# Linear attention followed by a routed and shared expert feed-forward layer

A Trainium2 kernel in raw Bass, and a series of changes to it. Each change is traced through the code, then its result is given.

The kernel runs eight batches of 1024 tokens through linear attention, a shared expert and a top-two router over eight experts. Each engine has its own instruction stream: PE does matmuls and transposes, ACT the table functions and copies, DVE normalisation, routing and element work, SP plain DMAs, and Pool the indirect scatters into `slots_dram` and `routed_dram`. A software pipeline runs the front of batch `f` beside the back of batch `f - 1`; a second phase then runs 136 units of 128 gathered rows, with four row buffers and two banks each of `bank_t`, `bank_g` and `bank_h`. A last phase combines the two routed rows of each token with the kept values. Semaphores order the engines against each other, with absolute counts derived from the batch or unit number, and DVE orders its own steps through `dve`, whose count is tracked in `base[0]` and `n[0]`.

## The inputs

The reference program's inputs, by name, type and shape:

~~~text
L0_attn_x: float32 [8, 1024, 128]
L0_attn_W_qkv: float32 [128, 384]
L0_attn_b_qkv: float32 [384]
L0_attn_W_proj: float32 [128, 128]
L0_attn_b_proj: float32 [128]
L0_ffn_ln_scale: float32 [128]
L0_ffn_ln_bias: float32 [128]
L0_ffn_gate_w: float32 [8, 128]
L0_ffn_Wg: float32 [8, 128, 256]
L0_ffn_Wu: float32 [8, 128, 256]
L0_ffn_Wd: float32 [8, 256, 128]
L0_ffn_sWg: float32 [128, 256]
L0_ffn_sWu: float32 [128, 256]
L0_ffn_sWd: float32 [256, 128]
~~~

## The kernel

This version passes the check below. Parts that the changes do not touch are left out, as marked.

~~~python
import concourse.bass as bass
from concourse import mybir
from contextlib import ExitStack
P = 128
E = 128
B, S = 8, 1024
NT = S // P
HEADS, D = 16, 8
INTER = 256
IC = INTER // P
NE = 8
TOK = B * S
CAP = TOK + P
ROW = E + 2
UNITS = 2 * TOK // P + NE
SLOTS = NE * CAP + NE * P
PADS = 2 * (NE * P + NE * P)
QU = 4
LN_EPS = 1e-5
EPS = 1e-5
SHIFT = 17
DVE_PAIR = 152
DVE_C = 32
KEEP = 2 * NT * E + 3 * NT
def program(nc, x, w_qkv, b_qkv, w_proj, b_proj, ln_scale, ln_bias, gate_w, wg, wu, wd, swg, swu, swd, out):
    f32, bf16, i32 = mybir.dt.float32, mybir.dt.bfloat16, mybir.dt.int32
    ALU, ACT, AX = mybir.AluOpType, mybir.ActivationFunctionType, mybir.AxisListType
# ... lines 28 to 30 left out
    slots_dram = nc.dram_tensor("slots_dram", (SLOTS, ROW), f32, kind="Internal").ap()
    routed_dram = nc.dram_tensor("routed_dram", (2 * TOK + PADS, E), f32, kind="Internal").ap()
    routed_v = routed_dram[0:2 * TOK, :].rearrange("(b p t) f -> b p (t f)", b=B, p=P)
    keep_dram = nc.dram_tensor("keep_dram", (B, P, KEEP), f32, kind="Internal").ap()
    ctx = ExitStack()
    with ctx:
        def sb(name, shape, dt=f32):
            return ctx.enter_context(nc.sbuf_tensor(name, shape, dt))
        def pb(name):
            return ctx.enter_context(nc.psum_tensor(name, [P, 512], f32))
        def sem(name):
            return ctx.enter_context(nc.semaphore(name))
# ... lines 43 to 118 left out
        slot_f = sb("slot_f", [P, 2 * NT])
        act_g = sb("act_g", [P, 2, INTER])
        hid = sb("hid", [P, 2, INTER])
        hidT = sb("hidT", [P, 2, INTER])
        xb = [sb(f"xb{i}", [P, ROW]) for i in range(QU)]
        xbT = sb("xbT", [P, 2, P])
        yb = [sb(f"yb{i}", [P, E]) for i in range(QU)]
        yi = [sb(f"yi{i}", [P, 1], i32) for i in range(QU)]
# ... lines 127 to 144 left out
        shift = sb("shift", [P, NT])
        bank_t = [pb("bank_t0"), pb("bank_t1")]
        bank_p = [pb("bank_p0"), pb("bank_p1")]
        bank_g = [pb("bank_g0"), pb("bank_g1")]
        bank_h = [pb("bank_h0"), pb("bank_h1")]
        w_loaded, sw_loaded, ew_loaded = sem("w_loaded"), sem("sw_loaded"), sem("ew_loaded")
        x_loaded = [sem("x_loaded0"), sem("x_loaded1")]
        consts = sem("consts")
        spare_in = sem("spare_in")
        setup = sem("setup")
        setup_ps = sem("setup_ps")
        attn_ps, xnT_ps, q_ps, kv_ps, sum_ps = sem("attn_ps"), sem("xnT_ps"), sem("q_ps"), sem("kv_ps"), sem("sum_ps")
        uT_ps, logit_ps, rank_ps = sem("uT_ps"), sem("logit_ps"), sem("rank_ps")
        gu_ps, ht_ps, y_ps, xbT_ps = sem("gu_ps"), sem("ht_ps"), sem("y_ps"), sem("xbT_ps")
        cnt_ps = sem("cnt_ps")
        xnT_sb, q_exp, kv_exp, uT_sb, r_done = sem("xnT_sb"), sem("q_exp"), sem("kv_exp"), sem("uT_sb"), sem("r_done")
        silu, ht_sb, y_sb = sem("silu"), sem("ht_sb"), sem("y_sb")
        out_add = sem("out_add")
        dve = sem("dve")
        dve_passed, pool_passed = sem("dve_passed"), sem("pool_passed")
        att_sb, pq_sb, pk_sb, kvm_sb, xn_sb, u_sb = sem("att_sb"), sem("pq_sb"), sem("pk_sb"), sem("kvm_sb"), sem("xn_sb"), sem("u_sb")
        x1_done = sem("x1_done")
        r_ready, oh_ready, slots_ready, keep_ready = sem("r_ready"), sem("oh_ready"), sem("slots_ready"), sem("keep_ready")
        hid_sb, xbT_sb, yi_sb = sem("hid_sb"), sem("xbT_sb"), sem("yi_sb")
        pads_ready, table_ready = sem("pads_ready"), sem("table_ready")
        res_ready = sem("res_ready")
        scattered = [sem("scattered0"), sem("scattered1")]
        kept = [sem("kept0"), sem("kept1")]
        pads_in = sem("pads_in")
        xb_in = [sem(f"xb_in{i}") for i in range(QU)]
        y_out = [sem(f"y_out{i}") for i in range(QU)]
        c_in = [sem("c_in0"), sem("c_in1")]
        stored = [sem("stored0"), sem("stored1")]
        def of(b, n, k=0):
            return b * n + k
        def is_int(b):
            return isinstance(b, int)
        def schedule(eng, step, back):
            step(1, 1)
            with eng.Fori(0, (B - 2) // 2) as j:
                step(j * 2 + 2, 0)
                step(j * 2 + 3, 1)
            back(B - 1, 1)
        block = ctx.enter_context(nc.Block())
        @block.sync
        def _(sp):
            sp.dma_start(xin[0][:, :, :], x_v[0, :, :]).then_inc(x_loaded[0], 16)
            sp.dma_start(wqkv[:, :], w_qkv).then_inc(w_loaded, 16)
            for i in range(3):
                sp.dma_start(bias3[i:i + 1, :], b_qkv.rearrange("(a n) -> a n", a=1)).then_inc(w_loaded, 16)
            sp.dma_start(gate_t[:, :], gate_w.rearrange("e f -> f e"), allow_slow_non_contiguous=True).then_inc(w_loaded, 16)
            sp.dma_start(ln_sc[:, :], ln_scale.rearrange("(f a) -> f a", a=1)).then_inc(w_loaded, 16)
            sp.dma_start(ln_bi[:, :], ln_bias.rearrange("(f a) -> f a", a=1)).then_inc(w_loaded, 16)
            sp.dma_start(xin[1][:, :, :], x_v[1, :, :]).then_inc(x_loaded[1], 16)
            sp.dma_start(swgu[:, 0:INTER], swg).then_inc(sw_loaded, 16)
            sp.dma_start(swgu[:, INTER:2 * INTER], swu).then_inc(sw_loaded, 16)
            sp.dma_start(swdn[:, :].rearrange("p (c n) -> p c n", c=IC), swd.rearrange("(c p) n -> p c n", p=P)).then_inc(sw_loaded, 16)
            sp.dma_start(wgu[:, :, 0:INTER], wg.rearrange("e p n -> p e n")).then_inc(ew_loaded, 16)
            sp.dma_start(wgu[:, :, INTER:2 * INTER], wu.rearrange("e p n -> p e n")).then_inc(ew_loaded, 16)
            for e in range(NE):
                sp.dma_start(wdn[:, e, :].rearrange("p (c n) -> p c n", c=IC), wd[e, :, :].rearrange("(c p) n -> p c n", p=P)).then_inc(ew_loaded, 16)
            sp.wait_ge(consts, 1)
            sp.dma_start(slots_dram[NE * CAP:SLOTS, :].rearrange("(p e) n -> p (e n)", p=P),
                         spare_rows[:, :, :].rearrange("p e n -> p (e n)")).then_inc(spare_in, 16)
            def store(k, par):
                sp.wait_ge(keep_ready, of(k, 1, 1))
                sp.wait_ge(y_sb, of(k, NT, NT))
                sp.dma_start(keep_dram[ds(k, 1), :, :].rearrange("b p n -> (b p) n"), keep[par][:, :]).then_inc(kept[par], 16)
            def step(f, par):
                if not is_int(f) or f < B - 1:
                    sp.wait_ge(x1_done, f)
                    sp.dma_start(xin[1 - par][:, :, :], x_v[ds(f + 1, 1), :, :].rearrange("b p (t n) -> (b p) t n", t=NT)).then_inc(x_loaded[1 - par], 16)
                store(f - 1, 1 - par)
            step(1, 1)
            with sp.Fori(0, (B - 4) // 2) as j:
                step(j * 2 + 2, 0)
                step(j * 2 + 3, 1)
            step(B - 2, 0)
            step(B - 1, 1)
            store(B - 1, 1)
            sp.wait_ge(table_ready, 1)
            sp.wait_ge(pads_in, 16 * NE)
            sp.wait_ge(spare_in, 16)
            for i in range(2):
                sp.wait_ge(scattered[i], 16 * 2 * NT * (B // 2))
            def load_unit(n, i):
                row = sp.value_load(unit_row[0:1, ds(n, 1)], min_val=0, max_val=SLOTS - P)
                sp.dma_start(xb[i][:, :], slots_dram[ds(row, P), :]).then_inc(xb_in[i], 16)
            for i in range(QU):
                load_unit(i, i)
            with sp.Fori(1, UNITS // QU) as j:
                for i in range(QU):
                    sp.wait_ge(xbT_ps, of(j, QU, i - QU + 1))
                    sp.wait_ge(yi_sb, of(j, QU, i - QU + 1))
                    load_unit(j * QU + i, i)
# ... lines 240 to 243 left out
            def load_c(b, par):
                sp.dma_start(keep[par][:, :], keep_dram[ds(b, 1), :, :].rearrange("b p n -> (b p) n")).then_inc(c_in[par], 16)
                sp.dma_start(yin[par][:, :, :, :].rearrange("p t k n -> p (t k n)"), routed_v[ds(b, 1), :, :].rearrange("b p n -> (b p) n")).then_inc(c_in[par], 16)
            def store_c(b, par):
                sp.wait_ge(out_add, of(b, NT, NT))
                sp.dma_start(out_v[ds(b, 1), :, :].rearrange("b p n -> (b p) n"), res[par][:, :, :].rearrange("p t n -> p (t n)")).then_inc(stored[par], 16)
            load_c(0, 0)
            load_c(1, 1)
            with sp.Fori(0, (B - 2) // 2) as j:
                for i in range(2):
                    store_c(j * 2 + i, i)
# ... lines 255 to 257 left out
            for i in range(2):
                sp.wait_ge(stored[i], 16 * (B // 2))
        @block.gpsimd
        def _(pool):
            g = nc.gpsimd
            n = [0]
            def link(ins):
                n[0] += 1
                ins.then_inc(setup, 1)
            link(g.memset(ident[:, :], 0.0))
            link(g.memset(ones[:, :], 1.0))
            link(g.memset(ones_bf[:, :], 1.0))
# ... lines 270 to 276 left out
            link(g.memset(total_bf[:, :], 0.0))
            link(g.iota(rank_of[:, :], [[-1, NE]], base=NE, channel_multiplier=0, allow_small_or_imprecise_dtypes=True))
            for e in range(NE):
                link(g.memset(region[:, e:e + 1], float(e * CAP)))
            link(g.iota(tok2[:, :].rearrange("p (b t) -> p b t", b=B), [[2 * S, B], [2, NT]], base=0, channel_multiplier=2 * NT, allow_small_or_imprecise_dtypes=True))
            link(g.iota(unit_no[:, :], [[1, UNITS]], base=0, channel_multiplier=0, allow_small_or_imprecise_dtypes=True))
            link(g.iota(part_no[:, :], [[0, NE]], base=0, channel_multiplier=1, allow_small_or_imprecise_dtypes=True))
            pool.wait_ge(setup, n[0])
            link(g.affine_select(out=ident[:, :], in_=ident[:, :], compare_op=ALU.not_equal, fill=1.0, base=0, pattern=[[-1, P]], channel_multiplier=1))
            link(g.affine_select(out=tri[:, :], in_=tri[:, :], compare_op=ALU.is_gt, fill=0.0, base=0, pattern=[[1, P]], channel_multiplier=-1))
            link(g.affine_select(out=lower8[:, :, :], in_=lower8[:, :, :], compare_op=ALU.is_ge, fill=0.0, base=0, pattern=[[1, NE], [-1, NE]], channel_multiplier=0))
            link(g.affine_select(out=head_mask[:, :], in_=head_mask[:, :], compare_op=ALU.is_ge, fill=0.0, base=0, pattern=[[-D, HEADS]], channel_multiplier=1))
            link(g.iota(pad_rows[:, :, E:E + 1], [[2 * P, NE], [0, 1]], base=2 * TOK, channel_multiplier=2, allow_small_or_imprecise_dtypes=True))
            link(g.iota(spare_rows[:, :, E:E + 1], [[2, NE], [0, 1]], base=2 * TOK + 2 * NE * P, channel_multiplier=2 * NE, allow_small_or_imprecise_dtypes=True))
            pool.wait_ge(setup, n[0])
            g.affine_select(out=head_mask[:, :], in_=head_mask[:, :], compare_op=ALU.is_ge, fill=0.0, base=D - 1, pattern=[[D, HEADS]], channel_multiplier=-1).then_inc(consts, 1)
            def scatter(k, par):
                pool.wait_ge(slots_ready, of(k, 1, 1))
                pool.sem_inc(pool_passed, 1)
                for t in range(NT):
                    for c in range(2):
                        g.indirect_dma_start(slots_dram, bass.IndirectOffsetOnAxis(ap=slot_i[par][:, c * NT + t:c * NT + t + 1], axis=0),
                                             u_row[par][:, t, :], None).then_inc(scattered[par], 16)
            scatter(0, 0)
            with pool.Fori(0, (B - 2) // 2) as j:
                scatter(j * 2 + 1, 1)
                scatter(j * 2 + 2, 0)
            scatter(B - 1, 1)
            pool.wait_ge(pads_ready, 1)
            for e in range(NE):
                g.indirect_dma_start(slots_dram, bass.IndirectOffsetOnAxis(ap=pad_i[:, e:e + 1], axis=0), pad_rows[:, e, :], None).then_inc(pads_in, 16)
            def scatter_y(n_, i):
                pool.wait_ge(y_sb, n_ + TOK // P + 1)
                pool.wait_ge(yi_sb, n_ + 1)
                pool.sem_inc(pool_passed, 1)
                g.indirect_dma_start(routed_dram, bass.IndirectOffsetOnAxis(ap=yi[i][:, 0:1], axis=0), yb[i][:, :], None).then_inc(y_out[i], 16)
            with pool.Fori(0, UNITS // QU) as j:
                for i in range(QU):
                    scatter_y(j * QU + i, i)
        @block.tensor
        def _(pe):
            mm = nc.tensor.matmul
            pe.wait_ge(consts, 1)
            pe.wait_ge(setup_ps, 1)
            mm(bank_h[0][:, 0:NE], ones[:, :], gate_s[:, :], start=True, stop=True)
            mm(bank_h[0][:, NE:2 * NE], ln_bi_w[:, :], gate_t[:, :], start=True, stop=True).then_inc(setup_ps, 1)
            def attn(k):
                pe.wait_ge(kvm_sb, of(k, 1, 1))
                pe.wait_ge(pq_sb, of(k, 2, 2))
                for i in range(4):
                    if i < 2:
                        pe.wait_ge(pk_sb, of(k, 4, 4))
                    else:
                        pe.wait_ge(att_sb, of(k, 4, i - 1))
                    for h in range(2):
                        t = 2 * i + h
                        last = mm(bank_p[i % 2][:, 256 * h:256 * h + E + HEADS], pqT[:, t * P:(t + 1) * P], kvm[:, :], start=True, stop=True)
                    last.then_inc(attn_ps, 1)
            def front(f):
                pe.wait_ge(xn_sb, of(f, 1, 1))
                for i in range(2):
                    if is_int(f) and f < 2:
                        if f == 1:
                            pe.wait_ge(kvm_sb, 1)
# ... lines 341 to 345 left out
                    for t in range(4 * i, 4 * i + 4):
                        last = nc.tensor.transpose(bank_t[i][:, (t % 4) * P:(t % 4 + 1) * P], xn[:, t, :], ident[:, :])
                    last.then_inc(xnT_ps, 1)
                for i in range(2):
                    pe.wait_ge(xnT_sb, of(f, 2, i + 1))
                    if not is_int(f) or f > 0:
                        pe.wait_ge(att_sb, of(f, 4, i - 1))
                    mm(bank_p[i][:, :], bias_bf[:, 0:E], ones_bf[:, :], start=True, stop=False)
# ... lines 354 to 370 left out
            def gate_up(n_, i, xT, w):
                if not is_int(n_) or n_ >= 2:
                    pe.wait_ge(hid_sb, n_ - 1)
                mm(bank_g[i][:, :], xT, w, start=True, stop=True).then_inc(gu_ps, 1)
            def hid_t(n_, i):
                pe.wait_ge(hid_sb, n_ + 1)
                if not is_int(n_) or n_ >= 2:
                    pe.wait_ge(ht_sb, n_ - 1)
                for c in range(IC):
                    last = nc.tensor.transpose(bank_h[i][:, c * P:(c + 1) * P], hid[:, i, c * P:(c + 1) * P], ident[:, :])
                last.then_inc(ht_ps, 1)
            def down(n_, i, w):
                pe.wait_ge(ht_sb, n_ + 1)
                if not is_int(n_) or n_ >= 2:
                    pe.wait_ge(y_sb, n_ - 1)
                for c in range(IC):
                    last = mm(bank_h[i][:, INTER:INTER + E], hidT[:, i, c * P:(c + 1) * P], w(c), start=c == 0, stop=c == IC - 1)
                last.then_inc(y_ps, 1)
            def back(k, par):
                for i in range(2):
                    pe.wait_ge(u_sb, of(k, 2, i + 1))
                    if not is_int(k) or k < B - 1:
                        if i == 0:
                            pe.wait_ge(kvm_sb, of(k, 1, 2))
                        else:
                            pe.wait_ge(xnT_sb, of(k, 2, 4))
                    else:
                        if i == 1:
                            pe.wait_ge(slots_ready, k)
                    for t in range(4 * i, 4 * i + 4):
                        last = nc.tensor.transpose(bank_t[i][:, (t % 4) * P:(t % 4 + 1) * P], u_row[par][:, t, 0:E], ident[:, :])
                    last.then_inc(uT_ps, 1)
                pe.wait_ge(uT_sb, of(k, 2, 2))
                for t in range(NT):
                    last = mm(bank_t[1][:, t * NE:(t + 1) * NE], uT[:, t * P:(t + 1) * P], gate_c[:, :], start=True, stop=True)
                last.then_inc(logit_ps, 1)
                for t in range(NT + 2):
                    n_ = k * NT + t
                    if t < NT:
                        gate_up(n_, t % 2, uT[:, t * P:(t + 1) * P], swgu[:, :])
                    if t >= 2:
                        down(n_ - 2, t % 2, lambda c: swdn[:, c * E:(c + 1) * E])
                    if 1 <= t <= NT:
                        hid_t(n_ - 1, (t - 1) % 2)
                    if t == 4:
                        pe.wait_ge(oh_ready, of(k, 1, 1))
                        o = bank_t[1]
                        oh = oh_bf[:, :, :].rearrange("p t e -> p (t e)")
                        mm(o[:, 64:128], tri[:, :], oh, start=True, stop=False)
                        for s in range(1, NT):
                            mm(o[:, 64 + s * NE:128], ones_bf[:, 0:P], oh[:, 0:(NT - s) * NE], start=False, stop=False)
                        mm(o[:, 64:128], ones_bf[:, 0:P], total_bf[:, :].unsqueeze(1).to_broadcast([P, NT, NE]), start=False, stop=True).then_inc(rank_ps, 1)
            def step(f, par):
                attn(f - 1)
                front(f)
                back(f - 1, 1 - par)
            def last_back(k, par):
                attn(k)
                back(k, par)
# ... lines 430 to 432 left out
            pe.wait_ge(sw_loaded, 16 * 3)
            schedule(pe, step, last_back)
            pe.wait_ge(oh_ready, B + 1)
            mm(bank_t[0][:, 0:NE], ones_bf[:, 0:P], total_bf[:, :], start=True, stop=True).then_inc(cnt_ps, 1)
            N0 = TOK // P
            pe.wait_ge(ew_loaded, 16 * (2 + NE))
            pe.wait_ge(table_ready, 1)
            def unit(j, i, first, final):
                n_ = j * QU + i
                e = pe.value_load(unit_e[0:1, ds(n_, 1)], min_val=0, max_val=NE - 1)
                pe.wait_ge(xbT_sb, n_ + 1)
                pe.wait_ge(hid_sb, n_ + N0 - 1)
                mm(bank_g[i % 2][:, :], xbT[:, i % 2, :], wgu[:, ds(e, 1), :].rearrange("p e n -> p (e n)"), start=True, stop=True).then_inc(gu_ps, 1)
                if not (final and i == QU - 1):
                    nx = (i + 1) % QU
                    pe.wait_ge(xb_in[nx], (j + (i + 1) // QU) * 16 + 16)
                    if not first or i >= 1:
                        pe.wait_ge(xbT_sb, n_)
                    nc.tensor.transpose(bank_t[nx % 2][:, 0:E], xb[nx][:, 0:E], ident[:, :]).then_inc(xbT_ps, 1)
                if not first or i >= 2:
                    routed_down(n_ - 2, i % 2)
                if not first or i >= 1:
                    hid_t(n_ + N0 - 1, (i + 1) % 2)
            def routed_down(n_, i):
                e = pe.value_load(unit_e[0:1, ds(n_, 1)], min_val=0, max_val=NE - 1)
                down(n_ + N0, i, lambda c: wdn[:, ds(e, 1), c * E:(c + 1) * E].rearrange("p e n -> p (e n)"))
            pe.wait_ge(xb_in[0], 16)
            nc.tensor.transpose(bank_t[0][:, 0:E], xb[0][:, 0:E], ident[:, :]).then_inc(xbT_ps, 1)
            NJ = UNITS // QU
            for i in range(QU):
                unit(0, i, True, False)
            with pe.Fori(1, NJ - 1) as j:
                for i in range(QU):
                    unit(j, i, False, False)
            for i in range(QU):
                unit(NJ - 1, i, False, True)
            routed_down(UNITS - 2, UNITS % 2)
            hid_t(UNITS - 1 + N0, (UNITS - 1) % 2)
            routed_down(UNITS - 1, (UNITS - 1) % 2)
        @block.scalar
        def _(act):
            A = nc.scalar.activation
            def front(f):
                for i in range(2):
                    act.wait_ge(xnT_ps, of(f, 2, i + 1))
                    A(xnT[:, i * 512:(i + 1) * 512], bank_t[i][:, :], ACT.Copy).then_inc(xnT_sb, 1)
                for i in range(2):
                    act.wait_ge(q_ps, of(f, 2, i + 1))
                    A(q_e[:, i, :], bank_p[i][:, :], ACT.Exp, bias=minus1[:, 0:1]).then_inc(q_exp, 1)
                for i in range(4):
                    act.wait_ge(kv_ps, of(f, 4, i + 1))
                    o = bank_p[i % 2][:, :].rearrange("p (h n) -> p h n", h=2)
                    A(v1[:, 2 * i:2 * i + 2, 0:E], o[:, :, E:2 * E], ACT.Copy)
                    A(k_e[:, i % 2, :, :], o[:, :, 0:E], ACT.Exp, bias=minus1[:, 0:1]).then_inc(kv_exp, 1)
            def silu_of(n_, i):
                act.wait_ge(gu_ps, n_ + 1)
                A(act_g[:, i, :], bank_g[i][:, 0:INTER], ACT.Silu).then_inc(silu, 1)
            def ht_of(n_, i):
                act.wait_ge(ht_ps, n_ + 1)
                A(hidT[:, i, :], bank_h[i][:, 0:INTER], ACT.Copy).then_inc(ht_sb, 1)
            def back(k, par):
                for i in range(2):
                    act.wait_ge(uT_ps, of(k, 2, i + 1))
                    A(uT[:, i * 512:(i + 1) * 512], bank_t[i][:, :], ACT.Copy).then_inc(uT_sb, 1)
                for t in range(NT + 2):
                    n_ = k * NT + t
                    if t < NT:
                        silu_of(n_, t % 2)
                    if t >= 2:
                        act.wait_ge(y_ps, n_ - 1)
                        A(keep[par][:, (NT + t - 2) * E:(NT + t - 1) * E], bank_h[t % 2][:, INTER:INTER + E], ACT.Copy).then_inc(y_sb, 1)
                    if 1 <= t <= NT:
                        ht_of(n_ - 1, (t - 1) % 2)
                act.wait_ge(r_ready, of(k, 1, 1))
                A(r_exp[:, :, :], r_in[:, :, :], ACT.Exp).then_inc(r_done, 1)
            def step(f, par):
                front(f)
                back(f - 1, 1 - par)
# ... lines 511 to 514 left out
            def unit(j, i, first):
                n_ = j * QU + i
                silu_of(n_ + N0, i % 2)
                if not first or i >= 2:
                    y_of(n_ - 2, (i - 2) % QU, j, first)
                if not first or i >= 1:
                    ht_of(n_ + N0 - 1, (i - 1) % 2)
            def y_of(n_, i, j, first):
                act.wait_ge(y_ps, n_ + N0 + 1)
                if not first:
                    act.wait_ge(y_out[i], (j - (1 if i >= 2 else 0)) * 16)
                A(yb[i][:, :], bank_h[i % 2][:, INTER:INTER + E], ACT.Copy).then_inc(y_sb, 1)
            for i in range(QU):
                unit(0, i, True)
            for i in range(QU):
# ... lines 530 to 532 left out
                ht_of(n_ + N0 - 1, (i - 1) % 2)
            with act.Fori(2, UNITS // QU) as j:
                for i in range(QU):
                    unit(j, i, False)
# ... lines 537 to 539 left out
            def final(b, par):
                for t in range(NT):
                    act.wait_ge(res_ready, of(b, NT, t + 1))
                    A(res[par][:, t, :], res[par][:, t, :], ACT.Identity, bias=shift[:, t:t + 1]).then_inc(out_add, 1)
            with act.Fori(0, B // 2) as j:
                final(j * 2, 0)
                final(j * 2 + 1, 1)
        @block.vector
        def _(dv):
            v = nc.vector
            base, n = [0], [0]
            def inc(ins):
                n[0] += 1
                ins.then_inc(dve, 1)
                return n[0]
            def wait(k=None):
                dv.wait_ge(dve, base[0] + (n[0] if k is None else k))
            def link(ins):
                inc(ins)
                wait()
            def rsqrt(dst, var, w, filler=()):
                it = iter(filler)
                def go(ins):
                    k = inc(ins)
                    for fn in it:
                        fn()
                        break
                    wait(k)
                go(v.tensor_scalar(dst.bitcast(i32), var.bitcast(i32), -0.5, float(0x5f3759df), ALU.mult, ALU.add))
                t = nt_[:, 0:w]
                for _ in range(3):
                    go(v.tensor_tensor(t, dst, dst, ALU.mult))
                    go(v.scalar_tensor_tensor(out=t, in0=t, scalar=-0.5, in1=var, op0=ALU.mult, op1=ALU.mult))
                    go(v.scalar_tensor_tensor(out=dst, in0=t, scalar=1.5, in1=dst, op0=ALU.add, op1=ALU.mult))
                for fn in it:
                    fn()
            def stats(src, st):
                for t in range(NT):
                    last = v.bn_stats(st[:, t, :], src(t))
                link(last)
            def aggr(st, mv):
                dv.sem_inc(dve_passed, 1)
                for t in range(NT):
                    last = v.bn_aggr(mv[:, t, :], st[:, t, :])
                link(last)
            minus_one = v.memset(minus1[:, :], -1.0)
            inc(minus_one)
            link(v.memset(bias_acc[:, :], 0.0))
            link(v.memset(bias_bf[:, :], 0.0))
            dv.wait_ge(consts, 1)
            dv.wait_ge(w_loaded, 16 * 7)
            link(v.tensor_scalar(bias3[0:3, 0:2 * E], bias3[0:3, 0:2 * E], 1.0, None, ALU.add))
            for i in range(3):
                link(v.tensor_copy(bias_part[0:3, :], bias3[0:3, :]))
                link(v.scalar_tensor_tensor(out=bias_acc[0:3, :], in0=bias_part[0:3, :], scalar=ident[0:3, i:i + 1], in1=bias_acc[0:3, :], op0=ALU.mult, op1=ALU.add))
                if i < 2:
                    link(v.tensor_tensor(bias3[0:3, :], bias3[0:3, :], bias_part[0:3, :], ALU.subtract))
# ... lines 597 to 599 left out
            dv.wait_ge(setup_ps, 2)
            v.tensor_copy(gate_b[:, :], bank_h[0][:, NE:2 * NE])
            v.scalar_tensor_tensor(out=gate_c[:, :], in0=bank_h[0][:, 0:NE], scalar=-1.0 / E, in1=gate_s[:, :], op0=ALU.mult, op1=ALU.add).then_inc(setup_ps, 1)
            def ln1(f, par, combined):
                xt = xin[par]
                dv.wait_ge(x_loaded[par], (f - par) * 8 + 16)
                stats(lambda t: xt[:, t, :], st_1)
                aggr(st_1, mv_1)
                link(v.tensor_scalar(ve[:, NT:2 * NT], mv_1[:, :, 1], LN_EPS, None, ALU.add))
                if not combined:
                    rsqrt(r_41[:, NT:2 * NT], ve[:, NT:2 * NT], NT)
            def xn_of(t, par, last=False):
                ins = v.tensor_scalar(xn[:, t, :], xin[par][:, t, :], mv_1[:, t, 0:1], r_41[:, NT + t:NT + t + 1], ALU.subtract, ALU.mult)
                if last:
                    ins.then_inc(xn_sb, 1)
            def phi_q(f, i):
                dv.wait_ge(q_exp, of(f, 2, i + 1))
                v.scalar_tensor_tensor(out=pqT[:, i * 512:(i + 1) * 512], in0=q_e[:, i, :], scalar=1.0, in1=bank_p[i][:, :],
                                       op0=ALU.min, op1=ALU.max).then_inc(pq_sb, 1)
            def phi_k(f, i):
                dv.wait_ge(kv_exp, of(f, 4, i + 1))
                v.scalar_tensor_tensor(out=pk[:, 2 * i:2 * i + 2, :], in0=k_e[:, i % 2, :, :], scalar=1.0,
                                       in1=bank_p[i % 2][:, :].rearrange("p (h n) -> p h n", h=2)[:, :, 0:E],
                                       op0=ALU.min, op1=ALU.max).then_inc(pk_sb, 1)
            def kv_mask(f):
                dv.wait_ge(sum_ps, of(f, 1, 1))
                v.tensor_tensor(kvm[:, 0:E].rearrange("p (h m) -> p h m", m=D), bank_t[0][:, 0:E].rearrange("p (h m) -> p h m", m=D),
                                head_mask[:, :].unsqueeze(2).to_broadcast([P, HEADS, D]), ALU.mult)
                v.tensor_scalar(kvm[:, E:E + HEADS], head_mask[:, :], bank_t[0][:, E:E + 1], None, ALU.mult).then_inc(kvm_sb, 1)
            def back(k, par, f):
                kp = keep[par]
# ... lines 631 to 681 left out
                def bc(a):
                    return a.unsqueeze(2).to_broadcast([P, NT, NE])
                def per_e(a):
                    return a.unsqueeze(1).to_broadcast([P, NT, NE])
                def lk(ins):
                    k_ = inc(ins)
                    count[0] += 1
                    if count[0] % 3 == 0:
                        for fn in units:
                            fn()
                            break
                    wait(k_)
# ... lines 694 to 715 left out
            def kept_at(k, par):
                return (k - par) * 8
            def scattered_at(k, par):
                return (k - par) * (8 * 2 * NT)
            def hidden(n_, i):
                dv.wait_ge(silu, n_ + 1)
                v.tensor_tensor(hid[:, i, :], act_g[:, i, :], bank_g[i][:, INTER:2 * INTER], ALU.mult).then_inc(hid_sb, 1)
            def back_end(k, par, rest):
                kp = keep[par]
                done = NT - len(rest)
                while done < 5:
                    rest.pop(0)()
                    done += 1
                dv.wait_ge(oh_ready, of(k, 1, 1))
                link(v.tensor_reduce(total_new[:, :], oh_bf[:, :, :].rearrange("p t e -> p e t"), AX.X, ALU.add))
                dv.wait_ge(rank_ps, of(k, 1, 1))
                inc(v.tensor_tensor(total[:, :], total[:, :], total_new[:, :], ALU.add))
                link(v.tensor_tensor(pos[:, :, :], bank_t[1][:, 64:128].rearrange("p (t e) -> p t e", e=NE), region[:, :].unsqueeze(1).to_broadcast([P, NT, NE]), ALU.add))
                inc(v.tensor_copy(total_bf[:, :], total[:, :]))
                inc(v.tensor_tensor(oh1[:, :, :], oh1[:, :, :], pos[:, :, :], ALU.mult))
                link(v.tensor_tensor(oh2[:, :, :], oh2[:, :, :], pos[:, :, :], ALU.mult))
                inc(v.tensor_reduce(slot_f[:, 0:NT], oh1[:, :, :], AX.X, ALU.add))
                link(v.tensor_reduce(slot_f[:, NT:2 * NT], oh2[:, :, :], AX.X, ALU.add))
                v.tensor_copy(slot_i[par][:, :], slot_f[:, :]).then_inc(slots_ready, 1)
                for fn in rest:
                    fn()
                dv.wait_ge(r_done, of(k, 1, 1))
                link(v.tensor_reduce(esum[:, :], r_exp[:, :, 0:NE], AX.X, ALU.add))
                link(v.scalar_tensor_tensor(out=den[:, :], in0=esum[:, :], scalar=EPS, in1=r_exp[:, :, NE], op0=ALU.mult, op1=ALU.add))
                link(v.tensor_scalar(den[:, :], den[:, :], 1.0, None, ALU.add))
                w0 = 2 * NT * E + NT
                link(v.reciprocal(kp[:, w0:w0 + NT], den[:, :]))
                v.tensor_tensor(kp[:, w0 + NT:w0 + 2 * NT], kp[:, w0:w0 + NT], r_exp[:, :, NE], ALU.mult).then_inc(keep_ready, 1)
            def step(f, par):
                back_end(f - 1, 1 - par, back(f - 1, 1 - par, f))
            ln1(0, 0, False)
            for t in range(NT):
                xn_of(t, 0, t == NT - 1)
            phi_q(0, 0)
            phi_q(0, 1)
            for i in range(4):
                phi_k(0, i)
            kv_mask(0)
            dv.wait_ge(xnT_ps, 2)
            ln1(1, 1, False)
            for t in range(NT):
                xn_of(t, 1, t == NT - 1)
            step(1, 1)
            start = base[0] + n[0]
            PAIR = DVE_PAIR
            LOOPS = (B - 4) // 2
            with dv.Fori(0, LOOPS) as j:
                base[0], n[0] = j * PAIR + start, 0
                step(j * 2 + 2, 0)
                step(j * 2 + 3, 1)
                assert n[0] == PAIR, f"DVE_PAIR = {n[0]}"
            base[0], n[0] = start + LOOPS * PAIR, 0
            step(B - 2, 0)
            step(B - 1, 1)
            back_end(B - 1, 1, back(B - 1, 1, None))
            dv.wait_ge(slots_ready, B)
            v.tensor_copy(total_bf[:, :], total[:, :]).then_inc(oh_ready, 1)
            dv.wait_ge(cnt_ps, 1)
            link(v.tensor_copy(cnt[:, :], bank_t[0][:, 0:NE]))
            inc(v.tensor_tensor(pad_f[:, :], cnt[:, :], region[:, :], ALU.add))
            link(v.tensor_scalar(tl_i[:, :], cnt[:, :], float(P - 1), None, ALU.add))
            inc(v.tensor_tensor(pad_f[:, :], pad_f[:, :], part_no[:, :], ALU.add))
            link(v.tensor_scalar(tl_s[:, :], tl_i[:, :], 7, None, ALU.arith_shift_right))
            v.tensor_copy(pad_i[:, :], pad_f[:, :]).then_inc(pads_ready, 1)
            link(v.tensor_copy(tl[:, :], tl_s[:, :]))
# ... lines 786 to 790 left out
            link(v.tensor_tensor(past[:, :, :], past[:, :, :], gain[:, :].unsqueeze(1).to_broadcast([P, UNITS, NE]), ALU.mult))
            link(v.tensor_reduce(pk_sum[:, :], past[:, :, :], AX.X, ALU.add))
            link(v.scalar_tensor_tensor(out=pk_i[:, :], in0=unit_no[:, :], scalar=float(P), in1=pk_sum[:, :], op0=ALU.mult, op1=ALU.add))
            inc(v.tensor_scalar(unit_row[:, :], pk_i[:, :], (1 << SHIFT) - 1, None, ALU.bitwise_and))
            link(v.tensor_scalar(unit_w[:, :], pk_i[:, :], SHIFT, None, ALU.arith_shift_right))
            inc(v.tensor_copy(unit_ef[:, :], unit_w[:, :]))
            v.tensor_scalar(unit_e[:, :], unit_w[:, :], float(NE - 1), None, ALU.min).then_inc(table_ready, 1)
            wait()
            N0 = TOK // P
            def x_copy(j, i, first):
                n_ = j * QU + i
                dv.wait_ge(xbT_ps, n_ + 1)
                v.tensor_copy(xbT[:, i % 2, :], bank_t[i % 2][:, 0:E]).then_inc(xbT_sb, 1)
                if not first:
                    dv.wait_ge(y_out[i], j * 16)
                v.tensor_scalar(yi[i][:, :], xb[i][:, E + 1:E + 2], unit_ef[:, ds(n_, 1)], xb[i][:, E:E + 1], ALU.not_equal, ALU.add).then_inc(yi_sb, 1)
            dv.wait_ge(xb_in[0], 16)
            x_copy(0, 0, True)
            for i in range(1, QU):
                x_copy(0, i, True)
                hidden(N0 + i - 1, (i - 1) % 2)
            with dv.Fori(1, UNITS // QU) as j:
                for i in range(QU):
                    x_copy(j, i, False)
                    hidden(j * QU + (i + N0 - 1), (i - 1) % 2)
            hidden(UNITS - 1 + N0, (UNITS - 1) % 2)
            def combine(b, par):
                kp = keep[par]
                w0 = 2 * NT * E + NT
                y = yin[par]
                dv.wait_ge(c_in[par], (b - par) * 16 + 32)
                for t in range(NT):
                    last = v.scalar_tensor_tensor(out=y[:, t, 0, :], in0=y[:, t, 0, :], scalar=kp[:, w0 + t:w0 + t + 1], in1=kp[:, (NT + t) * E:(NT + t + 1) * E], op0=ALU.mult, op1=ALU.add)
                link(last)
                for t in range(NT):
                    last = v.scalar_tensor_tensor(out=y[:, t, 0, :], in0=y[:, t, 1, :], scalar=kp[:, w0 + NT + t:w0 + NT + t + 1], in1=y[:, t, 0, :], op0=ALU.mult, op1=ALU.add)
                link(last)
                stats(lambda t: y[:, t, 0, :], st_a)
                aggr(st_a, mv_a)
                link(v.tensor_scalar(ve[:, 0:NT], mv_a[:, :, 1], LN_EPS, None, ALU.add))
                rsqrt(r_a[:, :], ve[:, 0:NT], NT)
                link(v.tensor_tensor(ve[:, 0:NT], mv_a[:, :, 0], r_a[:, :], ALU.mult))
                dv.wait_ge(out_add, of(b, NT))
                v.tensor_tensor(shift[:, :], kp[:, 2 * NT * E:2 * NT * E + NT], ve[:, 0:NT], ALU.subtract)
                dv.wait_ge(stored[par], (b - par) * 8)
                for t in range(NT):
                    v.scalar_tensor_tensor(out=res[par][:, t, :], in0=y[:, t, 0, :], scalar=r_a[:, t:t + 1], in1=kp[:, t * E:(t + 1) * E], op0=ALU.mult, op1=ALU.add).then_inc(res_ready, 1)
            combine(0, 0)
            combine(1, 1)
            start = base[0] + n[0]
            with dv.Fori(1, B // 2) as j:
                base[0], n[0] = (j - 1) * DVE_C + start, 0
                combine(j * 2, 0)
                combine(j * 2 + 1, 1)
                assert n[0] == DVE_C, f"DVE_C = {n[0]}"
_INS = ['L0_attn_x', 'L0_attn_W_qkv', 'L0_attn_b_qkv', 'L0_attn_W_proj', 'L0_attn_b_proj', 'L0_ffn_ln_scale',
        'L0_ffn_ln_bias', 'L0_ffn_gate_w', 'L0_ffn_Wg', 'L0_ffn_Wu', 'L0_ffn_Wd', 'L0_ffn_sWg', 'L0_ffn_sWu', 'L0_ffn_sWd']
def kernel(**inputs):
    import numpy as _np
    import concourse.bacc as _bacc
    from concourse import mybir as _mybir
    from concourse.bass_utils import run_bass_kernel_spmd as _run
    nc = _bacc.Bacc("TRN2", target_bir_lowering=False, num_devices=1)
    arrays, args = {}, []
    for name in _INS:
        a = _np.ascontiguousarray(inputs[name])
        arrays[f"in_{name}"] = a
        args.append(nc.dram_tensor(f"in_{name}", a.shape, _mybir.dt.from_np(a.dtype), kind="ExternalInput").ap())
    args.append(nc.dram_tensor("out_dram", (B, S, E), _mybir.dt.float32, kind="ExternalOutput").ap())
# ... lines 860 to 863 left out
~~~

## The check

Each version is built for the chip and then run in the instruction-level simulator with its race detector on. The run must end, and the outputs must be finite and agree with the reference within bounds. A version can fail by a data race (a PSUM bank conflict among them), a semaphore race, a deadlock, NaN or inf, wrong values, a read of memory that it has not written, or a refusal by the build. The simulator fills memory that was never written with NaN and refuses most reads of bytes that still belong to an earlier tile.

## Change 1, to the kernel above

~~~diff
--- before.py
+++ after.py
@@ -161,7 +161,6 @@
         silu, ht_sb, y_sb = sem("silu"), sem("ht_sb"), sem("y_sb")
         out_add = sem("out_add")
         dve = sem("dve")
-        dve_passed, pool_passed = sem("dve_passed"), sem("pool_passed")
         att_sb, pq_sb, pk_sb, kvm_sb, xn_sb, u_sb = sem("att_sb"), sem("pq_sb"), sem("pk_sb"), sem("kvm_sb"), sem("xn_sb"), sem("u_sb")
         x1_done = sem("x1_done")
         r_ready, oh_ready, slots_ready, keep_ready = sem("r_ready"), sem("oh_ready"), sem("slots_ready"), sem("keep_ready")
@@ -292,7 +291,6 @@
             g.affine_select(out=head_mask[:, :], in_=head_mask[:, :], compare_op=ALU.is_ge, fill=0.0, base=D - 1, pattern=[[D, HEADS]], channel_multiplier=-1).then_inc(consts, 1)
             def scatter(k, par):
                 pool.wait_ge(slots_ready, of(k, 1, 1))
-                pool.sem_inc(pool_passed, 1)
                 for t in range(NT):
                     for c in range(2):
                         g.indirect_dma_start(slots_dram, bass.IndirectOffsetOnAxis(ap=slot_i[par][:, c * NT + t:c * NT + t + 1], axis=0),
@@ -308,7 +306,6 @@
             def scatter_y(n_, i):
                 pool.wait_ge(y_sb, n_ + TOK // P + 1)
                 pool.wait_ge(yi_sb, n_ + 1)
-                pool.sem_inc(pool_passed, 1)
                 g.indirect_dma_start(routed_dram, bass.IndirectOffsetOnAxis(ap=yi[i][:, 0:1], axis=0), yb[i][:, :], None).then_inc(y_out[i], 16)
             with pool.Fori(0, UNITS // QU) as j:
                 for i in range(QU):
@@ -448,7 +445,7 @@
                     pe.wait_ge(xb_in[nx], (j + (i + 1) // QU) * 16 + 16)
                     if not first or i >= 1:
                         pe.wait_ge(xbT_sb, n_)
-                    nc.tensor.transpose(bank_t[nx % 2][:, 0:E], xb[nx][:, 0:E], ident[:, :]).then_inc(xbT_ps, 1)
+                    nc.tensor.transpose(bank_h[nx % 2][:, INTER + E:INTER + 2 * E], xb[nx][:, 0:E], ident[:, :]).then_inc(xbT_ps, 1)
                 if not first or i >= 2:
                     routed_down(n_ - 2, i % 2)
                 if not first or i >= 1:
@@ -457,7 +454,7 @@
                 e = pe.value_load(unit_e[0:1, ds(n_, 1)], min_val=0, max_val=NE - 1)
                 down(n_ + N0, i, lambda c: wdn[:, ds(e, 1), c * E:(c + 1) * E].rearrange("p e n -> p (e n)"))
             pe.wait_ge(xb_in[0], 16)
-            nc.tensor.transpose(bank_t[0][:, 0:E], xb[0][:, 0:E], ident[:, :]).then_inc(xbT_ps, 1)
+            nc.tensor.transpose(bank_h[0][:, INTER + E:INTER + 2 * E], xb[0][:, 0:E], ident[:, :]).then_inc(xbT_ps, 1)
             NJ = UNITS // QU
             for i in range(QU):
                 unit(0, i, True, False)
@@ -578,7 +575,6 @@
                     last = v.bn_stats(st[:, t, :], src(t))
                 link(last)
             def aggr(st, mv):
-                dv.sem_inc(dve_passed, 1)
                 for t in range(NT):
                     last = v.bn_aggr(mv[:, t, :], st[:, t, :])
                 link(last)
@@ -761,16 +757,15 @@
             for t in range(NT):
                 xn_of(t, 1, t == NT - 1)
             step(1, 1)
+            step(2, 0)
             start = base[0] + n[0]
-            PAIR = DVE_PAIR
             LOOPS = (B - 4) // 2
             with dv.Fori(0, LOOPS) as j:
-                base[0], n[0] = j * PAIR + start, 0
-                step(j * 2 + 2, 0)
+                base[0], n[0] = j * DVE_PAIR + start, 0
                 step(j * 2 + 3, 1)
-                assert n[0] == PAIR, f"DVE_PAIR = {n[0]}"
-            base[0], n[0] = start + LOOPS * PAIR, 0
-            step(B - 2, 0)
+                step(j * 2 + 4, 0)
+                assert n[0] == DVE_PAIR, f"DVE_PAIR = {n[0]}"
+            base[0], n[0] = start + LOOPS * DVE_PAIR, 0
             step(B - 1, 1)
             back_end(B - 1, 1, back(B - 1, 1, None))
             dv.wait_ge(slots_ready, B)
@@ -800,7 +795,7 @@
             def x_copy(j, i, first):
                 n_ = j * QU + i
                 dv.wait_ge(xbT_ps, n_ + 1)
-                v.tensor_copy(xbT[:, i % 2, :], bank_t[i % 2][:, 0:E]).then_inc(xbT_sb, 1)
+                v.tensor_copy(xbT[:, i % 2, :], bank_h[i % 2][:, INTER + E:INTER + 2 * E]).then_inc(xbT_sb, 1)
                 if not first:
                     dv.wait_ge(y_out[i], j * 16)
                 v.tensor_scalar(yi[i][:, :], xb[i][:, E + 1:E + 2], unit_ef[:, ds(n_, 1)], xb[i][:, E:E + 1], ALU.not_equal, ALU.add).then_inc(yi_sb, 1)
~~~

The change drops `dve_passed` and `pool_passed`, moves the routed transposes and the `x_copy` read from `bank_t` to the last columns of `bank_h`, and peels `step(2, 0)` off the vector loop. Two things are to be checked: whether transposes, `hid_t`, `down` and the readers of `bank_h` stay ordered where they share storage, and whether `base[0]` and `n[0]` match the `dve` count around the new loop.

`hid_t` writes columns 0 to 256 of `bank_h`, `down` 256 to 384, and the moved transposes 384 to 512. No bytes overlap, but all share one 2 KiB bank. In `unit(0, 1)` PE transposes `xb[2]` into `bank_h[0]`, which raises `xbT_ps` to 3, and then issues `hid_t(64, 0)` into the same bank. That call waits for `hid_sb` at 65 and `ht_sb` at 63. DVE raises `hid_sb` to 65 in `hidden(64, 0)`, ahead of `x_copy(0, 2, True)`, which itself waits only for `xbT_ps` at 3. So the copy's read and the `hid_t` write are unordered. The Trainium skill, page "PSUM — Partial Sum Buffer", makes that a collision even on disjoint columns.

ACT's `y_of` read for unit 0 is likewise unordered against the `xb[0]` transpose in `unit(0, 3)`, but that transpose follows a wait for `xbT_sb` at 4, so `x_copy(0, 2, True)` comes first.

The vector loop covers `f` 3 to 6 in two trips of 152 counts from a `start` taken after `step(2, 0)`; its counts match. The bank fault decides.

Verdict: it fails with a data race.

Result: the version failed with a data race.

~~~text
PsumBankConflict: PSUM bank conflict (core 0): DVE READ(bank_h0) and the earlier PE WRITE(bank_h0) both use PSUM bank 6, partitions 0-31, and nothing orders them: the earlier instruction is PE instruction #882 and engine DVE is only synchronized with PE instructions through #880. Two engines may not access one 2048-byte PSUM bank within the same 32-partition quadrant at the same time, reads included and whether or not their bytes overlap (here partitions 0-127 on PE and 0-127 on DVE): the bank is one single-ported RAM per partition and the hardware does not arbitrate. On trn2 the NEFF runs to completion and NRT reports TRAINIUM_NC_ERROR_TYPE_PSUM_COLLISION (NRT_EXEC_COMPLETED_WITH_ERR, code 1004), a colliding read can return corrupted data and a colliding Activation or DVE write is mostly dropped; measured for every pairing of a PE write, an Activation read or write and a DVE read or write in one block, clean across quadrants and across banks. Order the two with a semaphore wait, or put them on different banks. (neuron-cc's scheduler fences such pairs, in a pass concourse does not run; Tile serializes the accesses to each PSUM bank.)
[cut]
~~~

## Change 2, to the kernel above

~~~diff
--- before.py
+++ after.py
@@ -181,9 +181,11 @@
             return isinstance(b, int)
         def schedule(eng, step, back):
             step(1, 1)
-            with eng.Fori(0, (B - 2) // 2) as j:
-                step(j * 2 + 2, 0)
+            step(2, 0)
+            with eng.Fori(0, (B - 4) // 2) as j:
                 step(j * 2 + 3, 1)
+                step(j * 2 + 4, 0)
+            step(B - 1, 1)
             back(B - 1, 1)
         block = ctx.enter_context(nc.Block())
         @block.sync
@@ -215,13 +217,7 @@
                     sp.wait_ge(x1_done, f)
                     sp.dma_start(xin[1 - par][:, :, :], x_v[ds(f + 1, 1), :, :].rearrange("b p (t n) -> (b p) t n", t=NT)).then_inc(x_loaded[1 - par], 16)
                 store(f - 1, 1 - par)
-            step(1, 1)
-            with sp.Fori(0, (B - 4) // 2) as j:
-                step(j * 2 + 2, 0)
-                step(j * 2 + 3, 1)
-            step(B - 2, 0)
-            step(B - 1, 1)
-            store(B - 1, 1)
+            schedule(sp, step, store)
             sp.wait_ge(table_ready, 1)
             sp.wait_ge(pads_in, 16 * NE)
             sp.wait_ge(spare_in, 16)
@@ -292,7 +288,6 @@
             g.affine_select(out=head_mask[:, :], in_=head_mask[:, :], compare_op=ALU.is_ge, fill=0.0, base=D - 1, pattern=[[D, HEADS]], channel_multiplier=-1).then_inc(consts, 1)
             def scatter(k, par):
                 pool.wait_ge(slots_ready, of(k, 1, 1))
-                pool.sem_inc(pool_passed, 1)
                 for t in range(NT):
                     for c in range(2):
                         g.indirect_dma_start(slots_dram, bass.IndirectOffsetOnAxis(ap=slot_i[par][:, c * NT + t:c * NT + t + 1], axis=0),
@@ -457,7 +452,7 @@
                 e = pe.value_load(unit_e[0:1, ds(n_, 1)], min_val=0, max_val=NE - 1)
                 down(n_ + N0, i, lambda c: wdn[:, ds(e, 1), c * E:(c + 1) * E].rearrange("p e n -> p (e n)"))
             pe.wait_ge(xb_in[0], 16)
-            nc.tensor.transpose(bank_t[0][:, 0:E], xb[0][:, 0:E], ident[:, :]).then_inc(xbT_ps, 1)
+            nc.tensor.transpose(bank_h[0][:, INTER + E:INTER + 2 * E], xb[0][:, 0:E], ident[:, :]).then_inc(xbT_ps, 1)
             NJ = UNITS // QU
             for i in range(QU):
                 unit(0, i, True, False)
@@ -761,16 +756,15 @@
             for t in range(NT):
                 xn_of(t, 1, t == NT - 1)
             step(1, 1)
+            step(2, 0)
             start = base[0] + n[0]
-            PAIR = DVE_PAIR
             LOOPS = (B - 4) // 2
             with dv.Fori(0, LOOPS) as j:
-                base[0], n[0] = j * PAIR + start, 0
-                step(j * 2 + 2, 0)
+                base[0], n[0] = j * DVE_PAIR + start, 0
                 step(j * 2 + 3, 1)
-                assert n[0] == PAIR, f"DVE_PAIR = {n[0]}"
-            base[0], n[0] = start + LOOPS * PAIR, 0
-            step(B - 2, 0)
+                step(j * 2 + 4, 0)
+                assert n[0] == DVE_PAIR, f"DVE_PAIR = {n[0]}"
+            base[0], n[0] = start + LOOPS * DVE_PAIR, 0
             step(B - 1, 1)
             back_end(B - 1, 1, back(B - 1, 1, None))
             dv.wait_ge(slots_ready, B)
@@ -830,9 +824,11 @@
                 link(v.tensor_scalar(ve[:, 0:NT], mv_a[:, :, 1], LN_EPS, None, ALU.add))
                 rsqrt(r_a[:, :], ve[:, 0:NT], NT)
                 link(v.tensor_tensor(ve[:, 0:NT], mv_a[:, :, 0], r_a[:, :], ALU.mult))
-                dv.wait_ge(out_add, of(b, NT))
+                if not is_int(b) or b >= 1:
+                    dv.wait_ge(out_add, of(b, NT))
                 v.tensor_tensor(shift[:, :], kp[:, 2 * NT * E:2 * NT * E + NT], ve[:, 0:NT], ALU.subtract)
-                dv.wait_ge(stored[par], (b - par) * 8)
+                if not is_int(b) or b >= 2:
+                    dv.wait_ge(stored[par], (b - par) * 8)
                 for t in range(NT):
                     v.scalar_tensor_tensor(out=res[par][:, t, :], in0=y[:, t, 0, :], scalar=r_a[:, t:t + 1], in1=kp[:, t * E:(t + 1) * E], op0=ALU.mult, op1=ALU.add).then_inc(res_ready, 1)
             combine(0, 0)
~~~

The change peels the loops differently, drives `sp` through `schedule`, drops one `pool_passed` increment, skips two waits in `combine` for early `b`, and sends the first `xb[0]` transpose to `bank_h[0]`. Two things are to be checked: whether `x_copy(0, 0, True)` reads the columns which that transpose writes, and whether `schedule` gives each engine every `f` once with the right parity and `is_int` branch.

The first transpose of `xb[0]` writes `bank_h[0]`, columns 384 to 512, and raises `xbT_ps` to 1. `x_copy(0, 0, True)` waits for that 1 and copies `bank_t[i % 2][:, 0:E]`, which is `bank_t[0]`, columns 0 to 128. There `back(7, 1)` left the transpose of `u_row[1][:, 0, 0:E]`, and the matmul that raises `cnt_ps` then put expert counts over columns 0 to 8. All of it is written, and by earlier PE instructions, so the read is legal and ordered. But `xbT[:, 0, :]` receives 8 columns of counts and 120 tokens of batch 7. Unit 0 multiplies these by its expert's weights, while `yi[0]` still comes from the true `xb[0]`, so 128 wrong rows go to valid places in `routed_dram`.

`schedule` issues `f` 1, 2, then 3 to 6 in two trips, then 7, odd ones with parity 1. On `sp`, the integer 7 skips the load of a ninth batch. The waits skipped in `combine` asked for 0. The schedule holds, and the outputs carry unit 0's wrong rows.

Verdict: it gives wrong values.

Result: the version gave wrong values.

~~~text
output 0 (8, 1024, 128): relative error 4.693e-02 (under 2e-2 is asked for); farthest at (0, 56, 59): 3.2789502143859863 for -1.151474952697754
~~~

## Change 3, to the kernel above

This one passes the check and is taken as given; some later changes start from it.

~~~diff
--- before.py
+++ after.py
@@ -161,7 +161,6 @@
         silu, ht_sb, y_sb = sem("silu"), sem("ht_sb"), sem("y_sb")
         out_add = sem("out_add")
         dve = sem("dve")
-        dve_passed, pool_passed = sem("dve_passed"), sem("pool_passed")
         att_sb, pq_sb, pk_sb, kvm_sb, xn_sb, u_sb = sem("att_sb"), sem("pq_sb"), sem("pk_sb"), sem("kvm_sb"), sem("xn_sb"), sem("u_sb")
         x1_done = sem("x1_done")
         r_ready, oh_ready, slots_ready, keep_ready = sem("r_ready"), sem("oh_ready"), sem("slots_ready"), sem("keep_ready")
@@ -292,7 +291,6 @@
             g.affine_select(out=head_mask[:, :], in_=head_mask[:, :], compare_op=ALU.is_ge, fill=0.0, base=D - 1, pattern=[[D, HEADS]], channel_multiplier=-1).then_inc(consts, 1)
             def scatter(k, par):
                 pool.wait_ge(slots_ready, of(k, 1, 1))
-                pool.sem_inc(pool_passed, 1)
                 for t in range(NT):
                     for c in range(2):
                         g.indirect_dma_start(slots_dram, bass.IndirectOffsetOnAxis(ap=slot_i[par][:, c * NT + t:c * NT + t + 1], axis=0),
@@ -308,7 +306,6 @@
             def scatter_y(n_, i):
                 pool.wait_ge(y_sb, n_ + TOK // P + 1)
                 pool.wait_ge(yi_sb, n_ + 1)
-                pool.sem_inc(pool_passed, 1)
                 g.indirect_dma_start(routed_dram, bass.IndirectOffsetOnAxis(ap=yi[i][:, 0:1], axis=0), yb[i][:, :], None).then_inc(y_out[i], 16)
             with pool.Fori(0, UNITS // QU) as j:
                 for i in range(QU):
@@ -578,7 +575,6 @@
                     last = v.bn_stats(st[:, t, :], src(t))
                 link(last)
             def aggr(st, mv):
-                dv.sem_inc(dve_passed, 1)
                 for t in range(NT):
                     last = v.bn_aggr(mv[:, t, :], st[:, t, :])
                 link(last)
~~~

## Change 4, to the kernel above

~~~diff
--- before.py
+++ after.py
@@ -181,9 +181,11 @@
             return isinstance(b, int)
         def schedule(eng, step, back):
             step(1, 1)
-            with eng.Fori(0, (B - 2) // 2) as j:
-                step(j * 2 + 2, 0)
+            step(2, 0)
+            with eng.Fori(0, (B - 4) // 2) as j:
                 step(j * 2 + 3, 1)
+                step(j * 2 + 4, 0)
+            step(B - 1, 1)
             back(B - 1, 1)
         block = ctx.enter_context(nc.Block())
         @block.sync
@@ -215,13 +217,7 @@
                     sp.wait_ge(x1_done, f)
                     sp.dma_start(xin[1 - par][:, :, :], x_v[ds(f + 1, 1), :, :].rearrange("b p (t n) -> (b p) t n", t=NT)).then_inc(x_loaded[1 - par], 16)
                 store(f - 1, 1 - par)
-            step(1, 1)
-            with sp.Fori(0, (B - 4) // 2) as j:
-                step(j * 2 + 2, 0)
-                step(j * 2 + 3, 1)
-            step(B - 2, 0)
-            step(B - 1, 1)
-            store(B - 1, 1)
+            schedule(sp, step, store)
             sp.wait_ge(table_ready, 1)
             sp.wait_ge(pads_in, 16 * NE)
             sp.wait_ge(spare_in, 16)
@@ -292,7 +288,6 @@
             g.affine_select(out=head_mask[:, :], in_=head_mask[:, :], compare_op=ALU.is_ge, fill=0.0, base=D - 1, pattern=[[D, HEADS]], channel_multiplier=-1).then_inc(consts, 1)
             def scatter(k, par):
                 pool.wait_ge(slots_ready, of(k, 1, 1))
-                pool.sem_inc(pool_passed, 1)
                 for t in range(NT):
                     for c in range(2):
                         g.indirect_dma_start(slots_dram, bass.IndirectOffsetOnAxis(ap=slot_i[par][:, c * NT + t:c * NT + t + 1], axis=0),
@@ -761,16 +756,15 @@
             for t in range(NT):
                 xn_of(t, 1, t == NT - 1)
             step(1, 1)
+            step(2, 0)
             start = base[0] + n[0]
-            PAIR = DVE_PAIR
             LOOPS = (B - 4) // 2
             with dv.Fori(0, LOOPS) as j:
-                base[0], n[0] = j * PAIR + start, 0
-                step(j * 2 + 2, 0)
+                base[0], n[0] = j * DVE_PAIR + start, 0
                 step(j * 2 + 3, 1)
-                assert n[0] == PAIR, f"DVE_PAIR = {n[0]}"
-            base[0], n[0] = start + LOOPS * PAIR, 0
-            step(B - 2, 0)
+                step(j * 2 + 4, 0)
+                assert n[0] == DVE_PAIR, f"DVE_PAIR = {n[0]}"
+            base[0], n[0] = start + LOOPS * DVE_PAIR, 0
             step(B - 1, 1)
             back_end(B - 1, 1, back(B - 1, 1, None))
             dv.wait_ge(slots_ready, B)
@@ -830,9 +824,11 @@
                 link(v.tensor_scalar(ve[:, 0:NT], mv_a[:, :, 1], LN_EPS, None, ALU.add))
                 rsqrt(r_a[:, :], ve[:, 0:NT], NT)
                 link(v.tensor_tensor(ve[:, 0:NT], mv_a[:, :, 0], r_a[:, :], ALU.mult))
-                dv.wait_ge(out_add, of(b, NT))
+                if not is_int(b) or b >= 1:
+                    dv.wait_ge(out_add, of(b, NT))
                 v.tensor_tensor(shift[:, :], kp[:, 2 * NT * E:2 * NT * E + NT], ve[:, 0:NT], ALU.subtract)
-                dv.wait_ge(stored[par], (b - par) * 8)
+                if not is_int(b) or b >= 2:
+                    dv.wait_ge(stored[par], (b - par) * 8)
                 for t in range(NT):
                     v.scalar_tensor_tensor(out=res[par][:, t, :], in0=y[:, t, 0, :], scalar=r_a[:, t:t + 1], in1=kp[:, t * E:(t + 1) * E], op0=ALU.mult, op1=ALU.add).then_inc(res_ready, 1)
             combine(0, 0)
~~~

The change peels `step(2, 0)` and `step(B - 1, 1)` out of the loops, drives `sp` through `schedule`, drops one `pool_passed` increment, and makes two waits in `combine` conditional on `b`. Two things are to be checked: whether each engine runs every `f` once with the right parity and `is_int` branch, and whether `shift` and `res[par]` are free when `combine` skips `out_add` or `stored`.

`schedule` now issues `step(1, 1)`, `step(2, 0)`, two trips with `f` 3, 4 and 5, 6, then `step(7, 1)` and `back(7, 1)`. Every `f` from 1 to 7 occurs once, odd with parity 1. On `sp`, symbolic `f` ends at 6, so the load of `f + 1` ends at batch 7; the integer 7 fails `f < B - 1` and loads nothing. PE's `back` sees `k` 0 to 6 below `B - 1` and takes its other branch for the integer 7 alone. DVE runs the same sequence. Its `start` is taken after `step(2, 0)`, each trip holds one step of each parity for 152 counts, and `base[0]` leaves the loop at `start + 304`.

In `combine`, the `out_add` wait skipped at `b` 0 was for `of(0, NT)`, which is 0. The `stored` waits skipped at `b` 0 and 1 were for `(b - par) * 8`, also 0. A wait for 0 orders nothing. `combine(1, 1)` still waits for `out_add` at 8 before rewriting `shift`, and symbolic `b` keeps both waits, so `b` 2 needs `stored[0]` at 16, one whole store.

Verdict: it passes the check.

Result: the version passed the check.

## Change 5, on top of change 3

~~~diff
--- before.py
+++ after.py
@@ -454,7 +454,7 @@
                 e = pe.value_load(unit_e[0:1, ds(n_, 1)], min_val=0, max_val=NE - 1)
                 down(n_ + N0, i, lambda c: wdn[:, ds(e, 1), c * E:(c + 1) * E].rearrange("p e n -> p (e n)"))
             pe.wait_ge(xb_in[0], 16)
-            nc.tensor.transpose(bank_t[0][:, 0:E], xb[0][:, 0:E], ident[:, :]).then_inc(xbT_ps, 1)
+            nc.tensor.transpose(bank_h[0][:, INTER + E:INTER + 2 * E], xb[0][:, 0:E], ident[:, :]).then_inc(xbT_ps, 1)
             NJ = UNITS // QU
             for i in range(QU):
                 unit(0, i, True, False)
@@ -796,7 +796,7 @@
             def x_copy(j, i, first):
                 n_ = j * QU + i
                 dv.wait_ge(xbT_ps, n_ + 1)
-                v.tensor_copy(xbT[:, i % 2, :], bank_t[i % 2][:, 0:E]).then_inc(xbT_sb, 1)
+                v.tensor_copy(xbT[:, i % 2, :], bank_h[i % 2][:, INTER + E:INTER + 2 * E]).then_inc(xbT_sb, 1)
                 if not first:
                     dv.wait_ge(y_out[i], j * 16)
                 v.tensor_scalar(yi[i][:, :], xb[i][:, E + 1:E + 2], unit_ef[:, ds(n_, 1)], xb[i][:, E:E + 1], ALU.not_equal, ALU.add).then_inc(yi_sb, 1)
~~~

The change moves the first transpose of `xb[0]` and the `tensor_copy` in `x_copy` from `bank_t` to columns `INTER + E` to `INTER + 2 * E` of `bank_h`. Two things are to be checked: whether the transposes issued in `unit` write the columns that `x_copy` reads, and whether the accesses to `bank_h` by `hid_t`, `down` and `x_copy` stay ordered where they share storage.

`unit` still sends each transpose of `xb[nx]` to `bank_t[nx % 2][:, 0:E]`. `x_copy` now reads `bank_h[i % 2]`, columns 384 to 512. For unit 0 this works: the first transpose wrote those columns of `bank_h[0]`. For unit 1, `unit(0, 0)` puts the transpose of `xb[1]` into `bank_t[1]` and raises `xbT_ps` to 2. That releases `x_copy(0, 1, True)`, which reads columns 384 to 512 of `bank_h[1]`. `hid_t` fills columns 0 to 256 of that bank and `down` 256 to 384, so the range being read was never filled. The read is of unwritten PSUM, and on a chip it would feed unit 1 whatever the bank held before the kernel.

Sharing the bank holds a second fault. `hid_t(64, 0)` in `unit(0, 1)` writes `bank_h[0]` after waiting for `hid_sb` at 65 and `ht_sb` at 63, neither of which follows `x_copy(0, 2, True)` reading the same bank. That copy comes after `x_copy(0, 1, True)` on DVE, whose queue is in order, so the unwritten read is reached first.

Verdict: it reads memory that it has not written, or goes out of bounds.

Result: the version read memory that it had not written, or went out of bounds.

~~~text
RuntimeError: Attempt to read data for psum tensor bank_h1 (id: 8) accessed memory that's uninitialized
~~~

## Change 6, on top of change 4

~~~diff
--- before.py
+++ after.py
@@ -288,6 +288,7 @@
             g.affine_select(out=head_mask[:, :], in_=head_mask[:, :], compare_op=ALU.is_ge, fill=0.0, base=D - 1, pattern=[[D, HEADS]], channel_multiplier=-1).then_inc(consts, 1)
             def scatter(k, par):
                 pool.wait_ge(slots_ready, of(k, 1, 1))
+                pool.sem_inc(pool_passed, 1)
                 for t in range(NT):
                     for c in range(2):
                         g.indirect_dma_start(slots_dram, bass.IndirectOffsetOnAxis(ap=slot_i[par][:, c * NT + t:c * NT + t + 1], axis=0),
@@ -756,15 +757,16 @@
             for t in range(NT):
                 xn_of(t, 1, t == NT - 1)
             step(1, 1)
-            step(2, 0)
             start = base[0] + n[0]
+            PAIR = DVE_PAIR
             LOOPS = (B - 4) // 2
             with dv.Fori(0, LOOPS) as j:
-                base[0], n[0] = j * DVE_PAIR + start, 0
+                base[0], n[0] = j * PAIR + start, 0
+                step(j * 2 + 2, 0)
                 step(j * 2 + 3, 1)
-                step(j * 2 + 4, 0)
-                assert n[0] == DVE_PAIR, f"DVE_PAIR = {n[0]}"
-            base[0], n[0] = start + LOOPS * DVE_PAIR, 0
+                assert n[0] == PAIR, f"DVE_PAIR = {n[0]}"
+            base[0], n[0] = start + LOOPS * PAIR, 0
+            step(B - 2, 0)
             step(B - 1, 1)
             back_end(B - 1, 1, back(B - 1, 1, None))
             dv.wait_ge(slots_ready, B)
~~~

The change restores the `pool_passed` increment in `scatter` and returns the vector loop to bodies `j * 2 + 2` and `j * 2 + 3`, with `step(B - 2, 0)` after it, while `schedule` is kept. Two things are to be checked: whether the vector steps produce the semaphore counts that the engines under `schedule` await, in order, and whether `base[0]` and `n[0]` match the `dve` count around the loop.

DVE issues `step(1, 1)`, then `f` 2, 3 and 4, 5 in two trips, then `step(6, 0)` and `step(7, 1)`, then `back_end(7, 1, ...)`. The engines under `schedule` place 3, 4 and 5, 6 in their trips, but their waits are functions of the batch: `xn_sb` at `f + 1`, `kvm_sb` at `k + 1`, `keep_ready` at `k + 1`. `back_end(k, ...)` raises `slots_ready` and `keep_ready` once each, for `k` 0 to 7 in order, so count `k + 1` always belongs to batch `k`. Parity follows `f` on both sides: 0 for 2, 4, 6 and 1 for 1, 3, 5, 7.

`inc` raises `dve` and `n[0]` together. `start` is read after `step(1, 1)`; trip 0 begins at `start`, trip 1 at `start + 152`, and the code after the loop at `start + 304` with `n[0]` at 0. One even and one odd step fill a body, the 152 that the assert requires. Each `wait` therefore names the real count. In `scatter` the restored `sem_inc` stands behind the `slots_ready` wait and touches no buffer.

Verdict: it passes the check.

Result: the version passed the check.

## Change 7, on top of change 3

~~~diff
--- before.py
+++ after.py
@@ -445,7 +445,7 @@
                     pe.wait_ge(xb_in[nx], (j + (i + 1) // QU) * 16 + 16)
                     if not first or i >= 1:
                         pe.wait_ge(xbT_sb, n_)
-                    nc.tensor.transpose(bank_t[nx % 2][:, 0:E], xb[nx][:, 0:E], ident[:, :]).then_inc(xbT_ps, 1)
+                    nc.tensor.transpose(bank_h[nx % 2][:, INTER + E:INTER + 2 * E], xb[nx][:, 0:E], ident[:, :]).then_inc(xbT_ps, 1)
                 if not first or i >= 2:
                     routed_down(n_ - 2, i % 2)
                 if not first or i >= 1:
~~~

The change sends the transpose of `xb[nx]` in `unit` to columns `INTER + E` to `INTER + 2 * E` of `bank_h[nx % 2]` instead of `bank_t[nx % 2]`. Two things are to be checked: whether `x_copy` reads each transposed block from the bank and columns where `unit` puts it, and whether that write to `bank_h` is ordered against the other accesses where they share storage.

`x_copy` reads `bank_t[i % 2][:, 0:E]`, and only the first transpose of `xb[0]` still goes there. For unit 1 it copies `bank_t[1]`, where `back(7, 1)` left logits in columns 0 to 64 and ranks in 64 to 128. The data is wrong but written, so this first fault would show only when finished outputs are compared.

PE now writes `bank_h[0]` in `unit(0, 3)`, transposing `xb[0]` into columns 384 to 512. Before it, in `unit(0, 2)`, `routed_down(0, 0)` wrote columns 256 to 384 and raised `y_ps` to 65, on which ACT's `y_of` for unit 0 reads them. The transpose follows waits for `xbT_sb` at 4, `hid_sb` at 66 and `xb_in[0]` at 32. On DVE, `x_copy(0, 3, True)` and `hidden(65, 1)` need `silu` at no more than 66, from ACT's `unit(0, 1, True)`; the load needs `xbT_ps` and `yi_sb` at 1. None follows ACT's read in its `unit(0, 2, True)`. The Trainium skill, page "PSUM — Partial Sum Buffer", forbids this sharing of a bank and quadrant, and the race stands during the run, ahead of any comparison.

Verdict: it fails with a data race.

Result: the version failed with a data race.

~~~text
PsumBankConflict: PSUM bank conflict (core 0): Activation READ(bank_h0) and the earlier PE WRITE(bank_h0) both use PSUM bank 6, partitions 0-31, and nothing orders them: the earlier instruction is PE instruction #890 and engine Activation is only synchronized with PE instructions through #886. Two engines may not access one 2048-byte PSUM bank within the same 32-partition quadrant at the same time, reads included and whether or not their bytes overlap (here partitions 0-127 on PE and 0-127 on Activation): the bank is one single-ported RAM per partition and the hardware does not arbitrate. On trn2 the NEFF runs to completion and NRT reports TRAINIUM_NC_ERROR_TYPE_PSUM_COLLISION (NRT_EXEC_COMPLETED_WITH_ERR, code 1004), a colliding read can return corrupted data and a colliding Activation or DVE write is mostly dropped; measured for every pairing of a PE write, an Activation read or write and a DVE read or write in one block, clean across quadrants and across banks. Order the two with a semaphore wait, or put them on different banks. (neuron-cc's scheduler fences such pairs, in a pass concourse does not run; Tile serializes the accesses to each PSUM bank.)
[cut]
~~~
